# A change to a kernel

A Trainium2 kernel in raw Bass. Each change is traced through the code before it is run; then its result is given, and at the end why.

## The inputs

From the reference program:

~~~python
kernel_name = 'mk_gnn_resnorm_d4_gnn_r8_260f5a'
~~~

The reference program's inputs, by name, type and shape:

~~~text
x: float32 [1250, 512]
src: int32 [21250]
dst: int32 [21250]
edge_attr_4: float32 [21250, 4]
edge_attr_8: float32 [21250, 8]
L0_gnn_W_gat: float32 [512, 512]
L0_gnn_att_src: float32 [8, 64]
L0_gnn_att_dst: float32 [8, 64]
L0_gnn_gat_bias: float32 [512]
L0_gnn_bn_gamma: float32 [512]
L0_gnn_bn_beta: float32 [512]
L0_gnn_W_skip: float32 [512, 512]
L0_gnn_b_skip: float32 [512]
L1_gnn_W_up0: float32 [128, 128]
L1_gnn_W_up1: float32 [128, 128]
L1_gnn_W_mlp1: float32 [8, 64]
L1_gnn_W_mlp2: float32 [64, 64]
L1_gnn_W_mlp3: float32 [64, 64]
L1_gnn_W_mlp4: float32 [64, 512]
L1_gnn_W_out0: float32 [256, 128]
L1_gnn_W_out1: float32 [256, 128]
L2_gnn_W: float32 [512, 512]
L2_gnn_a: float32 [1024, 1]
L2_gnn_base_w: float32 [512, 512]
L2_gnn_spline_w: float32 [512, 512, 8]
L3_gnn_w: float32 [512, 1024]
~~~

## The kernel

This version passes the check below. Parts that the changes do not touch are left out, as marked.

~~~python
import numpy as np
import concourse.bass as bass
from concourse import mybir
from contextlib import ExitStack
N, D, E = 1250, 512, 21250
H, C = 8, 64
MUL, HID = 128, 64
NP, NB = 125, 10
KT = D // 128
EC = E // NP
GT = 4
GS = GT * 128
G = (E + NB * (GS - 1)) // GS
G += G % 2
RW = 16
R_DL, R_SRCF, R_SRCI, R_Y, R_F = 0, 1, 2, 4, 8
# ... lines 17 to 19 left out
SB = 10
ROUNDS = EC // SB
# ... lines 22 to 32 left out
        self.eng, self.sem, self.n, self.i, self.per, self.at = eng, sem, 0, None, 0, 0
    def link(self, ins):
        ins.then_inc(self.sem, 1)
        self.at += 1
        if self.i is None:
            self.n, self.at = self.n + self.at, 0
            self.eng.wait_ge(self.sem, self.n)
        else:
            self.eng.wait_ge(self.sem, self.i * self.per + (self.n + self.at))
# ... lines 42 to 46 left out
        self.i, self.per, self.at = i, per, 0
# ... lines 48 to 50 left out
        self.i, self.at = None, 0
def build(nc, a, out):
    f32, i32, u32 = mybir.dt.float32, mybir.dt.int32, mybir.dt.uint32
    f32r = mybir.dt.float32r
    bf16, f16, u16 = mybir.dt.bfloat16, mybir.dt.float16, mybir.dt.uint16
    ALU = mybir.AluOpType
    ACT = mybir.ActivationFunctionType
    X = mybir.AxisListType.X
    ctx = ExitStack()
    with ctx:
        def sb(name, shape, dt=f32):
            return ctx.enter_context(nc.sbuf_tensor(name, shape, dt))
        def dram(name, shape, dt=f32):
            return nc.dram_tensor(name, shape, dt, kind="Internal").ap()
        def sem(name):
            return ctx.enter_context(nc.semaphore(name))
        recs = dram("recs", ((G + 2) * GS, RW))
        as_rows = dram("as_rows", (2 * H, N))
        uv_rows = dram("uv_rows", (2 * H, N))
        uv2_rows = dram("uv2_rows", (2, N))
        h3_rows = dram("h3_rows", (G // 2, 128, GS))
        xup = dram("xup", (N, D))
        x_sb = sb("x_sb", [NP, NB, D])
# ... lines 74 to 78 left out
        ident = sb("ident", [128, 128])
        upper = sb("upper", [128, 128])
        ones = sb("ones", [128, 192])
        iota_src = sb("iota_src", [128, N], f16)
# ... lines 83 to 90 left out
        arena = sb("arena", [128, ARENA])
        def at(off, shape, dt=f32):
            size = int(np.prod(shape[1:]))
            words = size if dt in (f32, f32r, i32, u32) else (size + 1) // 2
            assert off + words <= ARENA
            v = arena[:shape[0], off:off + words]
            if dt != f32:
                v = v.bitcast(dt)
            if len(shape) == 3:
                v = v.rearrange("p (a b) -> p a b", a=shape[1])
            if len(shape) == 4:
                v = v.rearrange("p (a b c) -> p a b c", a=shape[1], b=shape[2])
            return v
        PS = ctx.enter_context(nc.psum_tensor("PS", [128, 8, 512], f32))
# ... lines 105 to 109 left out
        srci, dsti = nxt([NP, EC], i32), nxt([NP, EC], i32)
        dstf, blk, posf = (nxt([NP, EC]) for _ in range(3))
        pos = nxt([NP, EC], u32)
        mask, cum = nxt([NP, NB, EC]), nxt([NP, NB, EC])
        a4, a8, rec = nxt([NP, EC, 4]), nxt([NP, EC, 8]), nxt([NP, EC, RW])
# ... lines 115 to 117 left out
        tot, base = nxt([NP, NB]), nxt([NP, NB])
# ... lines 119 to 122 left out
        b_skip_b = at(12000, [NP, D])
        xT = at(13000, [128, KT, N])
        w_gat, w_skip = at(18000, [128, KT, D]), at(20048, [128, KT, D])
        att_b = at(22096, [128, 2, D])
        h_sb = at(23120, [NP, NB, D])
        wa = sb("wa", [128, KT, 2 * H])
        sc = sb("sc", [NP, NB, 2 * H])
        rows16 = cnt_s[0:2 * H, 0:2, :].rearrange("p a n -> p (a n)").bitcast(f32)
        mx1 = sb("mx1", [NP, NB])
        mxh = sb("mxh", [NP, H, NB])
        uv = sb("uv", [NP, NB, 2 * H])
        c8 = sb("c8", [NP, 2, NB])
        c2 = sb("c2", [NP, 2, NB])
# ... lines 136 to 149 stand in the diff
        uvrow_sb = at(8000, [2 * H, N])
        UV = at(0, [NP, 2, 2, N])
        wt = at(5000, [NP, WR, N])
# ... lines 153 to 177 left out
        gidx = sb("gidx", [128, 2, GT], u32)
        gslot = sb("gslot", [128, 2, GT * RW])
        P50 = at(0, [NP, NB, N])
# ... lines 181 to 187 stand in the diff
        st_b = at(10800, [NP, N])
        nomask2 = at(12100, [NP, NB, N], bf16)
# ... lines 190 to 195 stand in the diff
        sv, sa, sbb, sa2, sb2 = (at(o, [128, KT * HB * NP]) for o in (10000, 16600, 19100, 21600, 24100))
        cen = sb("cen", [128, NSPL])
        cslot = sb("cslot", [128, 2])
        w_l3 = at(0, [128, 2 * KT, D])
        cnt50 = at(4100, [NP, NB, N])
        z_sb = at(16700, [NP, NB, D])
# ... lines 202 to 213 left out
        s_cnt_flushed = sem("s_cnt_flushed")
        s_cnt_left = sem("s_cnt_left")
        s_cnt_ps = sem("s_cnt_ps")
# ... lines 217 to 221 left out
        s_cols_cp = sem("s_cols_cp")
        s_cols_ps = sem("s_cols_ps")
# ... lines 224 to 227 left out
        s_dve_chain = sem("s_dve_chain")
# ... lines 229 to 246 left out
        s_h_cp = sem("s_h_cp")
        s_h_ps = sem("s_h_ps")
# ... lines 249 to 252 left out
        s_l2_agg = sem("s_l2_agg")
        s_l2_cp = sem("s_l2_cp")
        s_ln_sd = sem("s_ln_sd")
        s_ln_var = sem("s_ln_var")
        s_max_stage = sem("s_max_stage")
# ... lines 258 to 262 left out
        s_nslot_ok = sem("s_nslot_ok")
        s_o_cp = sem("s_o_cp")
        s_o_ps = sem("s_o_ps")
        s_oh_ok = sem("s_oh_ok")
        s_oha_ok = sem("s_oha_ok")
        s_out_done = sem("s_out_done")
# ... lines 269 to 287 stand in the diff
        s_rrow_ok = sem("s_rrow_ok")
        s_sa_ok = sem("s_sa_ok")
        s_scat_done = sem("s_scat_done")
        s_scattered0 = sem("s_scattered0")
        s_scattered1 = sem("s_scattered1")
# ... lines 293 to 298 stand in the diff
        s_st_ps = sem("s_st_ps")
        s_staged = sem("s_staged")
        s_sv_ok = sem("s_sv_ok")
# ... lines 302 to 318 left out
        s_wa_ok = sem("s_wa_ok")
        s_wdiag_zero = sem("s_wdiag_zero")
        s_wg_in = sem("s_wg_in")
        s_wk_in = sem("s_wk_in")
        s_wl2_in = sem("s_wl2_in")
# ... lines 324 to 329 left out
        s_x_in = sem("s_x_in")
# ... lines 331 to 337 left out
        s_xt_cp = sem("s_xt_cp")
        s_xt_ps = sem("s_xt_ps")
# ... lines 340 to 352 left out
        def kview(w):
            return w.rearrange("(k p) n -> p k n", p=128)
# ... lines 355 to 357 left out
        def _(sp):
            sp.dma_start(dsti, a["dst"].rearrange("(p e) -> p e", p=NP)).then_inc(s_dst_in, 16)
# ... lines 360 to 367 left out
            sp.dma_start(x_sb[:], a["x"].rearrange("(b p) n -> p b n", p=NP)).then_inc(s_x_in, 16)
            sp.dma_start(w_gat, kview(a["L0_gnn_W_gat"])).then_inc(s_wg_in, 16)
            sp.dma_start(att_b[:, 0, :], bass_row(a["L0_gnn_att_src"].rearrange("h c -> (h c)"), 128)).then_inc(s_wg_in, 16)
            sp.dma_start(att_b[:, 1, :], bass_row(a["L0_gnn_att_dst"].rearrange("h c -> (h c)"), 128)).then_inc(s_wg_in, 16)
            sp.dma_start(w_skip, kview(a["L0_gnn_W_skip"])).then_inc(s_wk_in, 16)
            sp.dma_start(b_skip_b, bass_row(a["L0_gnn_b_skip"], NP)).then_inc(s_wk_in, 16)
            sp.wait_ge(s_wdiag_zero, 1)
            for q in range(2):
                sp.dma_start(w_m1[q * 8:q * 8 + 8, q * HID:(q + 1) * HID], a["L1_gnn_W_mlp1"]).then_inc(s_wm_in, 16)
                sp.dma_start(w_m2[q * HID:(q + 1) * HID, q * HID:(q + 1) * HID], a["L1_gnn_W_mlp2"]).then_inc(s_wm_in, 16)
# ... lines 378 to 395 stand in the diff
                for par in range(2):
# ... lines 397 to 406 stand in the diff
                    for q in range(2):
                        sp.dma_start(UV[:, par, q, :], uv_rows[bass.ds(i * 2 + (par + q * H), 1), :].to_broadcast([NP, N]))\
                          .then_inc(s_uv_in0 if par == 0 else s_uv_in1, 16)
            sp.wait_ge(s_norm_ok, H // 2 + 1)
# ... lines 411 to 414 left out
            sp.dma_start(w_o0, kview(a["L1_gnn_W_out0"])).then_inc(s_w1_in, 16)
            sp.dma_start(w_o1, kview(a["L1_gnn_W_out1"])).then_inc(s_w1_in, 16)
# ... lines 417 to 431 left out
            with sp.Fori(0, G // 2 - 1) as i:
                for par in range(2):
                    sp.wait_ge(s_h3_ok, i * 2 + (par + 1))
                    load_h3(i + 1, par)
# ... lines 436 to 443 stand in the diff
            spl = a["spline_wT"].rearrange("q (k p) n -> q p k n", p=128)
            for half in range(2):
                sp.wait_ge(s_sp_free, 10 * half + 1)
                sp.dma_start(w_sp[:, 0, :].rearrange("p (k n) -> p k n", k=KT), kview(a["base_wT"])).then_inc(s_wsp_in0, 16)
                with sp.Fori(0, NSPL // 2) as i:
# ... lines 449 to 456 left out
            sp.dma_start(w_l3, kview(a["w_l3T"])).then_inc(s_wl3_in, 16)
            for b in range(NB):
                sp.wait_ge(s_x_ok, 3 * NB + b + 1)
                sp.dma_start(out[b * NP:(b + 1) * NP, :], x_sb[:, b, :]).then_inc(s_out_done, 16)
            sp.wait_ge(s_out_done, 16 * NB)
        @block.gpsimd
        def _(pool):
# ... lines 464 to 482 left out
            pool.wait_ge(s_rec_ok, 1)
            def scatter_round(j, sl, n_staged, n_out):
# ... lines 485 to 489 left out
                pool.tensor_copy(stage_rec[:, sl, :, :], rec[:, bass.ds(j * SB, SB), :]).then_inc(s_staged, 1)
                pool.wait_ge(s_staged, n_staged)
                pool.nop(nofuse=True)
                for k in range(SB):
                    pool.indirect_dma_start(out=recs, out_offset=bass.IndirectOffsetOnAxis(stage_pos[:, sl, k:k + 1], 0),
# ... lines 495 to 497 left out
            scatter_round(2, 0, 3, 16 * SB)
            with pool.Fori(0, (ROUNDS - 3) // 2) as j:
# ... lines 500 to 510 stand in the diff
                    for hf in range(2):
                        ins = pool.tensor_copy(fsl[:, q, :, hf * 8:hf * 8 + 8],
                                               rec_sb[:, bass.ds(i * 4 + (2 * q + hf), 1), :]
                                               .rearrange("p a (t k) -> p (a t) k", k=RW)[:, :, R_F:R_F + 8])
# ... lines 515 to 548 left out
        def _(pe):
            t = nc.tensor
            def transposes(src, ready, done, copied, banks, copied0=0):
                for b in range(NB):
                    if ready is not None:
                        pe.wait_ge(*ready(b))
                    if b >= 2:
                        pe.wait_ge(copied, copied0 + b - 1)
                    for k in range(KT):
                        ins = t.transpose(PS[:, banks[b % 2], k * 128:k * 128 + NP], src(b, k), ident[:NP, :NP])
                    ins.then_inc(done, 1)
            def node_product(lhs, rhs, nk, done, copied, banks, cols=D):
                for b in range(NB):
                    if b >= 2:
                        pe.wait_ge(copied, b - 1)
                    for k in range(nk):
                        ins = t.matmul(PS[:NP, banks[b % 2], 0:cols], lhs(b, k), rhs(k), start=(k == 0), stop=(k == nk - 1))
                    ins.then_inc(done, 1)
            def blk_of(v):
                return lambda b, k: v[:, k, b * NP:(b + 1) * NP]
            def rows_product(w, nr, xt, done, b0):
                for q in range(3):
                    n0, n1 = q * 512, min(N, (q + 1) * 512)
                    for k in range(KT):
                        ins = t.matmul(PS[:nr, b0 + q, 0:n1 - n0], w[:, k, 0:nr], xt[:, k, n0:n1], start=(k == 0), stop=(k == KT - 1))
                    ins.then_inc(done, 1)
            def cols_product(w, nr, xt, done, bank):
                for b in range(NB):
                    for k in range(KT):
                        ins = t.matmul(PS[:NP, bank, b * nr:(b + 1) * nr], xt[:, k, b * NP:(b + 1) * NP], w[:, k, 0:nr],
                                       start=(k == 0), stop=(k == KT - 1))
                ins.then_inc(done, 1)
            def uv_transposes(src, nr, done, b0):
                for b in range(NB):
                    ins = t.transpose(PS[:nr, b0 + b // 4, (b % 4) * NP:(b % 4 + 1) * NP], src[:, b, 0:nr], ident[:NP, :NP])
                ins.then_inc(done, 1)
# ... lines 585 to 616 stand in the diff
                if b >= 2:
                    pe.wait_ge(s_cnts_cp, b - 1)
                for j in range(NB):
                    ins = t.transpose(PS[:NP, 3 * (b % 2) + j // 4, (j % 4) * NP:(j % 4 + 1) * NP],
                                      cnt_f[:, b % 2, j * NP:(j + 1) * NP], ident[:NP, :NP])
# ... lines 622 to 630 left out
            def edge_layer(l, w, n, n3):
                for q in range(2):
                    if l == 0:
                        pe.wait_ge(s_ft_cp, n + (q + 1))
                    else:
                        pe.wait_ge(s_hid_ok, n3 + (2 * (l - 1) + q + 1))
                    t.matmul(PS[:, 4 + q, :], w[:], fT[:, q, :] if l == 0 else hid[:, q, l - 1, :], start=True, stop=True)\
                        .then_inc(s_mlp_ps, 1)
            def edge_layers(n, n3, ahead):
# ... lines 640 to 644 left out
                for q in range(2):
                    pe.wait_ge(s_hid_ok, n3 + (4 + q + 1))
# ... lines 647 to 654 left out
            with pe.Fori(0, H // 2) as i:
                for par in range(2):
                    pe.wait_ge(s_hs_ok, i * 2 + (par + 1))
                    pe.wait_ge(s_head_free, i * 2 + (par + 1))
                    for sblk in range(NB):
                        pe.wait_ge(s_p_ok, i * (2 * NB) + (par * NB + sblk + 1))
                        for q in range(3):
                            n0, n1 = q * 512, min(N, (q + 1) * 512)
# ... lines 663 to 764 left out
            def agg_part(w, b0, k):
                for q in range(3):
                    n0, n1 = q * 512, min(N, (q + 1) * 512)
                    ins = t.matmul(PS[:, b0 + q, 0:n1 - n0], w, P50[:, k, n0:n1], start=(k == 0), stop=(k == NB - 1))
                return ins
            def x_feat(k, f):
                return x_sb[:, k, f * 128:(f + 1) * 128]
            for k in range(NB):
                pe.wait_ge(s_p2_ok, k + 1)
                for f in range(2):
# ... lines 775 to 785 stand in the diff
                        ins = t.matmul(PS[:NP, b, :], basis[:, slot, (k * HB + b) * NP:(k * HB + b + 1) * NP],
                                       w_sp[:, slot, k * D:(k + 1) * D], start=(first and k == 0), stop=(last and k == KT - 1),
# ... lines 788 to 836 left out
        def _(act):
            A = nc.scalar.activation
            def ln_sqrt(layer, b):
                act.wait_ge(s_ln_var, (layer - 1) * NB + b + 1)
                A(rstd[:, b:b + 1], mv[:, b, 1:2], ACT.Sqrt, bias=epsc[:NP, :]).then_inc(s_ln_sd, 1)
            def evac_T(dst, done, copied, banks, layer=0, then=None):
                if layer:
                    ln_sqrt(layer, 0)
                for b in range(NB):
                    if layer and b + 1 < NB:
                        ln_sqrt(layer, b + 1)
                    act.wait_ge(done, b + 1)
                    A(dst[:, :, b * NP:(b + 1) * NP],
                      PS[:, banks[b % 2], :].rearrange("p (k n) -> p k n", k=KT)[:, :, 0:NP], ACT.Copy).then_inc(copied, 1)
                    if then and b >= 1:
                        then(b - 1)
                if then:
                    then(NB - 1)
            def evac_rows(dst, nr, done, copied, b0):
                for q in range(3):
                    n0, n1 = q * 512, min(N, (q + 1) * 512)
                    act.wait_ge(done, q + 1)
                    A(dst[:, n0:n1], PS[:nr, b0 + q, 0:n1 - n0], ACT.Copy).then_inc(copied, 1)
            def evac_uv(dst, nr, b0, ok, done):
                act.wait_ge(done, 1)
                for q in range(3):
# ... lines 863 to 878 stand in the diff
                A(oh_dst[:, par * GT + GT - 1, 0:NP], ohtmp[:], ACT.Relu, scale=-1.0, bias=1.0).then_inc(s_oha_ok, 1)
                act.wait_ge(s_oha_ok, n)
            def counts_out(par, n):
                act.wait_ge(s_cnt_ps, n + 2)
# ... lines 883 to 894 stand in the diff
            for b in range(NB):
                act.wait_ge(s_cntt_ps, b + 1)
                for q in range(3):
                    j0, j1 = 4 * q, min(NB, 4 * q + 4)
                    ins = A(cnt_s[:, j0:j1, b * NP:(b + 1) * NP],
# ... lines 900 to 903 left out
            def feat_in(n):
                for q in range(2):
                    act.wait_ge(s_ft_ps, n + (q + 3))
                    A(fT[:, q, :], PS[:16, 6 + q, :], ACT.Copy).then_inc(s_ft_cp, 1)
            def edge_silu(n, n3, n8, ahead):
                for l in range(3):
                    if l == 2 and ahead:
                        feat_in(n + 2)
                    for q in range(2):
                        act.wait_ge(s_mlp_ps, n3 + (2 * l + q + 1))
                        if l == 2:
                            act.wait_ge(s_h3_out0 if q == 0 else s_h3_out1, n8 + 16)
                        A(hid[:, q, l, :], PS[:, 4 + q, :], ACT.Silu, scale=sc0 if l == 0 else sc1).then_inc(s_hid_ok, 1)
                for q in range(2):
                    act.wait_ge(s_hid_ok, n3 + (4 + q + 1))
# ... lines 919 to 926 left out
            act.sem_inc(s_mlp_done, 2)
# ... lines 928 to 938 left out
            def next_features(h, par):
                act.wait_ge(s_pv_done, h * NB + WR)
                c0 = (1 - par) * 2 * C
# ... lines 942 to 1005 left out
            def x2_in(b):
                act.wait_ge(s_xt2_ps, b + 1)
                A(xT2[:, :, b * NP:(b + 1) * NP],
                  PS[:, 6 + b % 2, :].rearrange("p (k n) -> p k n", k=KT)[:, :, 0:NP], ACT.Copy).then_inc(s_xt2_cp, 1)
# ... lines 1010 to 1031 left out
            A(sc[:, :, 0:2], PS[:NP, 3, 0:NB * 2].rearrange("p (b n) -> p b n", n=2), ACT.Copy).then_inc(s_cols2_cp, 1)
            evac_uv(uvrow2, 2, 0, s_uvrow2_ok, s_uvt2_ps)
            for k in range(NB):
                act.wait_ge(s_t2_ok, k + 1)
# ... lines 1036 to 1043 stand in the diff
                av = aggT[:, :, half * HW:(half + 1) * HW]
                def as3(v):
                    return v.rearrange("p (k n) -> p k n", k=KT)
                act.wait_ge(s_aggT_ok, half + 1)
                act.wait_ge(s_sp_free, 10 * half + 1)
                A(as3(basis[:, 0, :]), av, ACT.Silu).then_inc(s_silu_ok, 1)
                with act.Fori(0, NSPL // 2) as i:
                    for par in range(2):
                        act.wait_ge(s_cslot_ok, i * 2 + (8 * half + par + 1))
                        A(as3(sv), av, ACT.Abs, scale=KAPPA / STEP, bias=cslot[:, par:par + 1]).then_inc(s_sv_ok, 1)
                        act.wait_ge(s_sa_ok, i * 4 + (16 * half + 2 * par + 1))
                        A(sa2, sa, ACT.Square).then_inc(s_sq2_ok, 1)
                        act.wait_ge(s_sa_ok, i * 4 + (16 * half + 2 * par + 2))
                        A(sb2, sbb, ACT.Square).then_inc(s_sq2_ok, 1)
            def z_out(b):
                act.wait_ge(s_z_ps, b + 1)
                A(z_sb[:, b, :], PS[:NP, 5 + b % 2, :], ACT.Copy).then_inc(s_z_cp, 1)
# ... lines 1061 to 1064 left out
        def _(dve):
# ... lines 1066 to 1083 left out
            v.tensor_copy(tot, cum[:, :, EC - 1]).then_inc(s_tot_ok, 1)
            dve.wait_ge(s_rec_in, 48)
            v.scalar_tensor_tensor(rec[:, :, R_DL], blk, float(-NP), dstf, ALU.mult, ALU.add)
            v.tensor_copy(rec[:, :, R_SRCF], srci)
            v.tensor_copy(rec[:, :, R_SRCI].bitcast(i32), srci)
# ... lines 1089 to 1095 stand in the diff
            link(v.tensor_tensor_scan(gend, ones[:, :NB], ngf, 0.0, ALU.mult, ALU.add))
# ... lines 1097 to 1137 stand in the diff
            dve.sem_inc(s_h3_out0, 16)
# ... lines 1139 to 1152 stand in the diff
                dve.wait_ge(s_cnt_left, ps_count + 2)
                dve.wait_ge(s_cnt_flushed, ps_count + 1)
                dstv = cnt_d[:, bass.ds(bv * N, N)]
# ... lines 1156 to 1165 stand in the diff
            cd = cnt_d[:].rearrange("p (b n) -> p b n", n=N)
            for b in range(NB):
                if b >= 2:
                    dve.wait_ge(s_cntt_ps, b - 1)
                v.tensor_copy(cnt_f[:, b % 2, :], cd[:, b, :]).then_inc(s_cntf_ok, 1)
# ... lines 1171 to 1185 left out
            dve.sem_inc(s_asb_free, 2)
            dve.sem_inc(s_max_stage, 1)
            with dve.Fori(0, H // 2) as i:
                ch.enter(i, 2 * NB)
                for par in range(2):
# ... lines 1191 to 1196 left out
                    v.tensor_copy(mxh[:, bass.ds(i * 2 + par, 1), :].rearrange("p a b -> p (a b)"), mx1[:]).then_inc(s_asb_free, 1)
                    dve.wait_ge(s_asb_free, i * 2 + (par + 3))
            ch.leave(H // 2)
            dve.wait_ge(s_asb_free, 2 + H)
            dve.sem_inc(s_max_stage, 1)
# ... lines 1202 to 1211 left out
            softmax_terms(H, sc[:, :, H:2 * H], sc[:, :, 0:H].rearrange("p b h -> p h b"),
                          mxh[:].rearrange("p h b -> p b h"), False)
            dve.sem_inc(s_uv_ok, 1)
            dve.sem_inc(s_uv_free, 2)
# ... lines 1216 to 1221 stand in the diff
                v.scalar_tensor_tensor(dst, e, 1.0, cm, ALU.min, ALU.mult).then_inc(ok, 1)
            def first_step(h, i, par, sblk):
                if sblk == 0:
                    v.tensor_copy(c8[:, par, :], sc8[:, bass.ds(h, 1), :].rearrange("p a b -> p (a b)"))
                    link(v.tensor_copy(c2[:, par, :], sc2[:, bass.ds(h, 1), :].rearrange("p a b -> p (a b)")))
# ... lines 1227 to 1229 left out
            def recip(i):
# ... lines 1231 to 1234 left out
                v.tensor_tensor(o_i, o_i, rrow, ALU.mult).then_inc(s_norm_ok, 1)
            def dve_head(h, i, par, last=False, rec=None):
                for sblk in range(NB):
# ... lines 1238 to 1243 left out
                    if sblk + LEAD == NB:
                        dve.wait_ge(s_t_ok, h * NB + NB)
                        dve.sem_inc(s_uv_free, 1)
# ... lines 1247 to 1283 left out
            def layernorm(layer, add, had=0):
                n0 = (layer - 1) * NB
# ... lines 1286 to 1355 left out
            dve.sem_inc(s_h3_ok, 1)
# ... lines 1357 to 1362 left out
            dve.sem_inc(s_acc_done, 1)
            oscale = SILU2 * HID ** -0.5 * (2 * MUL) ** -0.5 / 10.0
            def add2(b):
# ... lines 1366 to 1368 left out
                v.scalar_tensor_tensor(xv, PS[:NP, 4 + b % 2, MUL:D].rearrange("p (m u) -> p m u", m=3), oscale, xv,
                                       ALU.mult, ALU.add).then_inc(s_y1_cp, 1)
                dve.wait_ge(s_y1_cp, b + 1)
            layernorm(2, add2)
            v.tensor_copy(w_rep, wa2[:, :, 1:2].to_broadcast([128, KT, NP])).then_inc(s_wrep_ok, 1)
# ... lines 1374 to 1379 left out
            link(v.scalar_tensor_tensor(mx1[:], mx1[:], 0.5 * NEG, mx1[:], ALU.is_gt, ALU.mult))
            dve.wait_ge(s_cols2_cp, 1)
            softmax_terms(1, sc[:, :, 0:1], sc[:, :, 1:2].rearrange("p b h -> p h b"), mx1[:].unsqueeze(2), True)
            v.tensor_copy(c8[:, 0, :], sc8[:, 0, :])
            link(v.tensor_copy(c2[:, 0, :], sc2[:, 0, :]))
# ... lines 1385 to 1400 stand in the diff
            for half in range(2):
                cols = slice(half * HB * NP, (half + 1) * HB * NP)
                v.tensor_tensor(aggT[:, :, cols], aggr[:, :, cols],
                                rden2[:, cols].unsqueeze(1).to_broadcast([128, KT, HB * NP]), ALU.mult).then_inc(s_aggT_ok, 1)
            dve.wait_ge(s_aggT_ok, 2)
            for half in range(2):
                with dve.Fori(0, NSPL // 2) as i:
                    ch.enter(i, 4)
                    for par in range(2):
                        slot = 1 - par
                        v.tensor_copy(cslot[:, par:par + 1], cen[:, bass.ds(i * 2 + par, 1)]).then_inc(s_cslot_ok, 1)
# ... lines 1412 to 1419 left out
                        v.scalar_tensor_tensor(basis[:, slot, :], sb2, 4.0, sa2, ALU.mult, ALU.subtract).then_inc(s_basis_ok, 1)
                ch.leave(NSPL // 2)
                dve.wait_ge(s_sp_free, 9 * half + 11)
                if half == 0:
                    for b in range(HB):
                        v.tensor_tensor(x_sb[:, b, :], x_sb[:, b, :], PS[:NP, b, :], ALU.add).then_inc(s_y2_cp, 1)
# ... lines 1426 to 1428 left out
            def add3(b):
                v.tensor_tensor(x_sb[:, b, :], x_sb[:, b, :], PS[:NP, b - HB, :], ALU.add).then_inc(s_y2_cp, 1)
# ... lines 1431 to 1469 left out
~~~

## The check

Each version is built for the chip and then run in the instruction-level simulator with its race detector on. The run must end, and the outputs must be finite and agree with the reference within bounds. A version can fail by a data race, a semaphore race, a deadlock, NaN or inf, wrong values, a read of memory that it has not written, or a refusal by the build. The simulator fills memory that was never written with NaN and refuses most reads of bytes that still belong to an earlier tile. The race detector takes semaphore waits and drains, with what follows from them, as order. Queue order serves between TensorE's matmuls and transposes, except in the row-tile case below; on another engine it does not order a compute instruction's write after an earlier compute instruction's read, whatever the distance. It also counts as data races, when nothing orders them, two engines on one PSUM bank and 32-partition quadrant, reads included; two matmuls from different row tiles of one tiling mode into one bank and quadrant; and two Pool instructions in which different Q7 cores both read or both write the same 16 partitions, the cores being counted from each operand's start partition. A wait on an engine's compute instruction covers its earlier compute instructions. Most reads of SBUF or PSUM bytes last written under another tensor's name are refused, padding included.

## Change 1, to the kernel above

~~~diff
--- before.py
+++ after.py
@@ -136,14 +136,22 @@
         sc8 = sb("sc8", [NP, H, NB])
         sc2 = sb("sc2", [NP, H, NB])
         rden = sb("rden", [NP, NB])
-        oh_src = at(0, [128, 2 * GT, N], bf16)
-        oh_dst = at(5000, [128, 2 * GT, NP + 1], bf16)
-        cnt_f = at(5600, [NP, 2, N])
+        NT = G * GT
+        tile_i, lane_i = dsti, blk.bitcast(i32)
+        tile_f, lane_f = dstf, posf
+        dl1 = at(5800, [NP, EC])
+        lane_src = at(1020, [NP, 2 * SB, 128], f16)
+        lane_dl = at(2300, [NP, 2 * SB, 128], f16)
+        tile_oh = at(3580, [NP, 2 * SB, NT], f16)
+        srt = sb("srt", [128, 2, NT])
+        oh_src = at(1020, [128, 2 * GT, N], bf16)
+        oh_dst = at(11000, [128, 2 * GT, NP + 1], bf16)
+        cnt_f = at(1020, [NP, 2, N])
         rec_sb = at(9300, [128, G + 2, GT * RW])
-        pslot = sb("pslot", [128, 2, GT * RW])
+        pslot = sb("pslot", [128, 2, 2 * GT])
         nslot = sb("nslot", [128, 2])
         ohtmp = sb("ohtmp", [128, NP])
-        cnt_ev = at(5600, [NP, 2, N], u16)
+        cnt_ev = at(28300, [NP, 2, N], u16)
         nomask = at(13000, [NP, NB, N], bf16)
         as_b = at(2000, [NP, 2, N])
         junk = at(4600, [NP, 2, N], bf16)
@@ -181,7 +189,7 @@
         UV2 = at(12500, [NP, 2, N])
         t2, e2 = at(15000, [NP, 2, N]), at(17500, [NP, 2, N])
         wa2 = sb("wa2", [128, KT, 2])
-        w_l2, a_b, tmp2 = at(18000, [128, KT, D]), at(22096, [128, 2, D]), at(20048, [128, D])
+        w_l2, a_b, tmp2 = at(13000, [128, KT, D]), at(15048, [128, 2, D]), at(16072, [128, D])
         xT2 = at(20440, [128, KT, N])
         w_rep = at(0, [128, KT, NP])
         uvrow2 = at(9500, [2, N])
@@ -190,6 +198,7 @@
         junk2 = at(18800, [NP, 2, N], bf16)
         aggr = at(16600, [128, KT, N])
         rden2 = at(21700, [128, N])
+        Psum = at(25500, [NP, N])
         aggT = at(0, [128, KT, N])
         basis = at(5000, [128, 2, KT * HB * NP])
         w_sp = at(12500, [128, 2, KT * D])
@@ -269,19 +278,19 @@
         s_p2_ok = sem("s_p2_ok")
         s_p3_ok = sem("s_p3_ok")
         s_p_ok = sem("s_p_ok")
-        s_prefix_cp = sem("s_prefix_cp")
-        s_prefix_ps = sem("s_prefix_ps")
+        s_order_cp = sem("s_order_cp")
+        s_order_ps = sem("s_order_ps")
         s_prod_ok = sem("s_prod_ok")
         s_pslot_ok = sem("s_pslot_ok")
         s_pv_done = sem("s_pv_done")
         s_q_ok = sem("s_q_ok")
         s_qa_ok = sem("s_qa_ok")
         s_y_ok = sem("s_y_ok")
+        s_psum_ok = sem("s_psum_ok")
         s_rec_in = sem("s_rec_in")
         s_rec_ok = sem("s_rec_ok")
         s_recs_clear = sem("s_recs_clear")
         s_recs_in = sem("s_recs_in")
-        s_rows2_out = sem("s_rows2_out")
         s_rows_cp = sem("s_rows_cp")
         s_rows_out = sem("s_rows_out")
         s_rows_ps = sem("s_rows_ps")
@@ -293,6 +302,7 @@
         s_silu_ok = sem("s_silu_ok")
         s_skip_cp = sem("s_skip_cp")
         s_skip_ps = sem("s_skip_ps")
+        s_sort_ok = sem("s_sort_ok")
         s_sp_free = sem("s_sp_free")
         s_sq2_ok = sem("s_sq2_ok")
         s_st_ok = sem("s_st_ok")
@@ -378,18 +388,12 @@
                 sp.dma_start(w_m3[q * HID:(q + 1) * HID, q * HID:(q + 1) * HID], a["L1_gnn_W_mlp3"]).then_inc(s_wm_in, 16)
             for q, name in enumerate(("L0_gnn_gat_bias", "L0_gnn_bn_gamma", "L0_gnn_bn_beta")):
                 sp.dma_start(bnp[:, q, :], a[name]).then_inc(s_bn_in, 16)
-            sp.wait_ge(s_h_ps, NB)
-            sp.wait_ge(s_wa_ok, 1)
-            sp.dma_start(w_l2, kview(a["L2_gnn_W"])).then_inc(s_wl2_in, 16)
-            av = a["L2_gnn_a"].rearrange("(q n) k -> q (n k)", q=2)
-            for q in range(2):
-                sp.dma_start(a_b[:, q, :], av[q:q + 1, :].to_broadcast([128, D])).then_inc(s_wl2_in, 16)
+            sp.wait_ge(s_rows_cp, 3)
+            sp.dma_start(as_rows, rows16).then_inc(s_rows_out, 16)
+            sp.wait_ge(s_cnt_flushed, G + 2)
             sp.wait_ge(s_scattered0, 16 * SB * (ROUNDS // 2 + 1))
             sp.wait_ge(s_scattered1, 16 * SB * (ROUNDS // 2))
-            sp.wait_ge(s_wa_ok, 2)
             sp.dma_start(rec_sb[:], recs.rearrange("(g p t) k -> p g (t k)", p=128, t=GT)).then_inc(s_recs_in, 16)
-            sp.wait_ge(s_rows_cp, 3)
-            sp.dma_start(as_rows, rows16).then_inc(s_rows_out, 16)
             sp.wait_ge(s_rows_out, 16)
             sp.wait_ge(s_max_stage, 1)
             with sp.Fori(0, H // 2) as i:
@@ -397,10 +401,14 @@
                     sp.wait_ge(s_asb_free, i * 2 + (par + 1))
                     sp.dma_start(as_b[:, par, :], as_rows[bass.ds(i * 2 + par, 1), :].to_broadcast([NP, N]))\
                       .then_inc(s_asb_in0 if par == 0 else s_asb_in1, 16)
+            sp.wait_ge(s_max_stage, 2)
+            sp.dma_start(w_l2, kview(a["L2_gnn_W"])).then_inc(s_wl2_in, 16)
+            av = a["L2_gnn_a"].rearrange("(q n) k -> q (n k)", q=2)
+            for q in range(2):
+                sp.dma_start(a_b[:, q, :], av[q:q + 1, :].to_broadcast([128, D])).then_inc(s_wl2_in, 16)
             sp.wait_ge(s_uvrow_ok, 1)
             sp.dma_start(uv_rows, uvrow_sb).then_inc(s_rows_out, 16)
             sp.wait_ge(s_rows_out, 32)
-            sp.wait_ge(s_max_stage, 2)
             with sp.Fori(0, H // 2) as i:
                 for par in range(2):
                     sp.wait_ge(s_uv_free, i * 2 + (par + 1))
@@ -436,8 +444,8 @@
                     sp.wait_ge(s_gidx_ok, i * 2 + (par + 1))
                     load_recs(i + 1, par)
             sp.wait_ge(s_uvrow2_ok, 1)
-            sp.dma_start(uv2_rows, uvrow2).then_inc(s_rows2_out, 16)
-            sp.wait_ge(s_rows2_out, 16)
+            sp.dma_start(uv2_rows, uvrow2).then_inc(s_rows_out, 16)
+            sp.wait_ge(s_rows_out, 48)
             for q in range(2):
                 sp.dma_start(UV2[:, q, :], uv2_rows[q:q + 1, :].to_broadcast([NP, N])).then_inc(s_uv2_in, 16)
             sp.wait_ge(s_p2_ok, NB)
@@ -500,11 +508,6 @@
                 scatter_round(j * 2 + 3, 1, j * 2 + 4, j * (16 * SB) + 16 * SB)
                 scatter_round(j * 2 + 4, 0, j * 2 + 5, j * (16 * SB) + 2 * 16 * SB)
             pool.wait_ge(s_recs_in, 16)
-            with pool.Fori(0, G // 2) as i:
-                for par in range(2):
-                    pool.wait_ge(s_cnt_ps, i * 2 + (par + 1))
-                    pool.tensor_copy(pslot[:, par, :], rec_sb[:, bass.ds(i * 2 + par, 1), :].rearrange("p a k -> p (a k)"))\
-                        .then_inc(s_pslot_ok, 1)
             with pool.Fori(0, G // 4) as i:
                 for q in range(2):
                     pool.wait_ge(s_ft_ps, i * 2 + (q + 1))
@@ -585,32 +588,74 @@
             pe.wait_ge(s_consts, 1)
             pe.wait_ge(s_tot_ok, 1)
             t.matmul(PS[:NP, 5, 0:NB], upper[:NP, :NP], tot, start=True, stop=True)
-            t.matmul(PS[:, 5, 16:16 + NB], ones[:NP, 0:128], tot, start=True, stop=True).then_inc(s_prefix_ps, 1)
-            pe.wait_ge(s_x_in, 16)
-            transposes(lambda b, k: x_sb[:, b, k * 128:(k + 1) * 128], None, s_xt_ps, s_xt_cp, (6, 7))
-            pe.wait_ge(s_wg_in, 48)
-            pe.wait_ge(s_xt_cp, NB)
-            node_product(blk_of(xT), lambda k: w_gat[:, k, :], KT, s_h_ps, s_h_cp, (6, 7))
-            pe.wait_ge(s_wa_ok, 1)
-            rows_product(wa, 2 * H, xT, s_rows_ps, 0)
-            cols_product(wa, 2 * H, xT, s_cols_ps, 3)
+            t.matmul(PS[:, 5, 16:16 + NB], ones[:NP, 0:128], tot, start=True, stop=True).then_inc(s_order_ps, 1)
+            def sort_batch(j):
+                pe.wait_ge(s_sort_ok, j + 1)
+                for n in range(SB):
+                    r = (j % 2) * SB + n
+                    for q, lane in enumerate((lane_src, lane_dl)):
+                        ins = t.matmul(PS[:, q, 0:NT], lane[:, r, :], tile_oh[:, r, :],
+                                       start=(j == 0 and n == 0), stop=(j == ROUNDS - 1 and n == SB - 1))
+                ins.then_inc(s_order_ps, 1)
+            def x_block(b):
+                if b == 0:
+                    pe.wait_ge(s_order_cp, 1)
+                    pe.wait_ge(s_x_in, 16)
+                if b >= 2:
+                    pe.wait_ge(s_xt_cp, b - 1)
+                for k in range(KT):
+                    ins = t.transpose(PS[:, 4 + b % 2, k * 128:k * 128 + NP], x_sb[:, b, k * 128:(k + 1) * 128], ident[:NP, :NP])
+                ins.then_inc(s_xt_ps, 1)
+            def node_block(b, w, done, copied):
+                if b >= 2:
+                    pe.wait_ge(copied, b - 1)
+                for k in range(KT):
+                    ins = t.matmul(PS[:NP, 6 + b % 2, :], xT[:, k, b * NP:(b + 1) * NP], w[:, k, :], start=(k == 0), stop=(k == KT - 1))
+                ins.then_inc(done, 1)
+            def row_part(q):
+                if q == 0:
+                    pe.wait_ge(s_wa_ok, 1)
+                if q == 2:
+                    pe.wait_ge(s_rows_cp, 1)
+                n0, n1 = q * 512, min(N, (q + 1) * 512)
+                for k in range(KT):
+                    ins = t.matmul(PS[:2 * H, 2 + q % 2, 0:n1 - n0], wa[:, k, :], xT[:, k, n0:n1], start=(k == 0), stop=(k == KT - 1))
+                ins.then_inc(s_rows_ps, 1)
+            for j in range(ROUNDS):
+                sort_batch(j)
+                b = j - 4
+                if 0 <= b < NB:
+                    x_block(b)
+                if 1 <= b <= NB:
+                    pe.wait_ge(s_xt_cp, b)
+                    if b == 1:
+                        pe.wait_ge(s_wg_in, 48)
+                    node_block(b - 1, w_gat, s_h_ps, s_h_cp)
+                if j >= ROUNDS - 2:
+                    row_part(j - (ROUNDS - 2))
+            row_part(2)
+            cols_product(wa, 2 * H, xT, s_cols_ps, 4)
             pe.wait_ge(s_wk_in, 32)
             pe.wait_ge(s_h_cp, NB)
-            node_product(blk_of(xT), lambda k: w_skip[:, k, :], KT, s_skip_ps, s_skip_cp, (6, 7))
             pe.wait_ge(s_rows_cp, 3)
             pe.wait_ge(s_cols_cp, 1)
-            pe.wait_ge(s_prefix_cp, 1)
-            with pe.Fori(0, G // 2) as i:
-                for par in range(2):
-                    pe.wait_ge(s_oh_ok, i * 2 + (par + 1))
-                    pe.wait_ge(s_oha_ok, i * 2 + (par + 1))
-                    pe.wait_ge(s_cnt_left, i * 2 + (par + 1))
-                    for k in range(GT):
-                        for q in range(3):
-                            n0, n1 = q * 512, min(N, (q + 1) * 512)
-                            ins = t.matmul(PS[:NP, 3 * par + q, 0:n1 - n0], oh_dst[:, par * GT + k, 0:NP],
-                                           oh_src[:, par * GT + k, n0:n1], start=(k == 0), stop=(k == GT - 1))
-                    ins.then_inc(s_cnt_ps, 1)
+            pe.wait_ge(s_order_cp, 3)
+            def count_groups(g0, pairs):
+                with pe.Fori(0, pairs) as i:
+                    for par in range(2):
+                        pe.wait_ge(s_oh_ok, i * 2 + (g0 + par + 1))
+                        pe.wait_ge(s_oha_ok, i * 2 + (g0 + par + 1))
+                        pe.wait_ge(s_cnt_left, i * 2 + (g0 + par + 1))
+                        for k in range(GT):
+                            for q in range(3):
+                                n0, n1 = q * 512, min(N, (q + 1) * 512)
+                                ins = t.matmul(PS[:NP, 3 * par + q, 0:n1 - n0], oh_dst[:, par * GT + k, 0:NP],
+                                               oh_src[:, par * GT + k, n0:n1], start=(k == 0), stop=(k == GT - 1))
+                        ins.then_inc(s_cnt_ps, 1)
+            for b in range(NB):
+                count_groups(4 * b, 2)
+                node_block(b, w_skip, s_skip_ps, s_skip_cp)
+            count_groups(4 * NB, G // 2 - 2 * NB)
             pe.wait_ge(s_cnt_flushed, G + 2)
             for b in range(NB):
                 pe.wait_ge(s_cntf_ok, b + 1)
@@ -775,11 +820,20 @@
                     ins = agg_part(x_feat(k, f), 3 * f, k)
                     if k == NB - 1:
                         ins.then_inc(s_l2_agg, 1)
-            for n, (b0, f) in enumerate(((0, 2), (3, None), (0, 3))):
-                pe.wait_ge(s_l2_cp, n + 1)
+            def all_parts(f, b0):
                 for k in range(NB):
-                    ins = agg_part(ones[:NP, 0:128] if f is None else x_feat(k, f), b0, k)
+                    ins = agg_part(x_feat(k, f), b0, k)
                 ins.then_inc(s_l2_agg, 1)
+            pe.wait_ge(s_l2_cp, 1)
+            pe.wait_ge(s_psum_ok, NB - 1)
+            for q in range(3):
+                n0, n1 = q * 512, min(N, (q + 1) * 512)
+                ins = t.matmul(PS[:, q, 0:n1 - n0], ones[:NP, 0:128], Psum[:, n0:n1], start=True, stop=True)
+            ins.then_inc(s_l2_agg, 1)
+            pe.wait_ge(s_l2_cp, 2)
+            all_parts(2, 3)
+            pe.wait_ge(s_psum_ok, NB)
+            all_parts(3, 0)
             def spline_step(slot, first, last):
                 for b in range(HB):
                     for k in range(KT):
@@ -863,16 +917,27 @@
                     n0, n1 = q * 4 * NP, min(N, (q + 1) * 4 * NP)
                     ins = A(dst[:, n0:n1], PS[:nr, b0 + q, 0:n1 - n0], ACT.Copy)
                 ins.then_inc(ok, 1)
-            evac_T(xT, s_xt_ps, s_xt_cp, (6, 7))
-            for b in range(NB):
-                act.wait_ge(s_h_ps, b + 1)
-                A(h_sb[:, b, :], PS[:NP, 6 + b % 2, :], ACT.Copy).then_inc(s_h_cp, 1)
-            evac_rows(rows16, 2 * H, s_rows_ps, s_rows_cp, 0)
+            for b in range(NB + 1):
+                if b < NB:
+                    act.wait_ge(s_xt_ps, b + 1)
+                    A(xT[:, :, b * NP:(b + 1) * NP],
+                      PS[:, 4 + b % 2, :].rearrange("p (k n) -> p k n", k=KT)[:, :, 0:NP], ACT.Copy).then_inc(s_xt_cp, 1)
+                if b >= 1:
+                    act.wait_ge(s_h_ps, b)
+                    A(h_sb[:, b - 1, :], PS[:NP, 6 + (b - 1) % 2, :], ACT.Copy).then_inc(s_h_cp, 1)
+            for q in range(3):
+                n0, n1 = q * 512, min(N, (q + 1) * 512)
+                act.wait_ge(s_rows_ps, q + 1)
+                A(rows16[:, n0:n1], PS[:2 * H, 2 + q % 2, 0:n1 - n0], ACT.Copy).then_inc(s_rows_cp, 1)
             act.wait_ge(s_cols_ps, 1)
-            A(sc[:].rearrange("p b n -> p (b n)"), PS[:NP, 3, 0:NB * 2 * H], ACT.Copy).then_inc(s_cols_cp, 1)
-            def last_onehot(par, n, n3):
+            A(sc[:].rearrange("p b n -> p (b n)"), PS[:NP, 4, 0:NB * 2 * H], ACT.Copy).then_inc(s_cols_cp, 1)
+            act.wait_ge(s_order_cp, 3)
+            def last_onehot(par, g, n, n3):
+                act.wait_ge(s_cnt_ps, n)
+                A(pslot[:, par, :].rearrange("p (q t) -> p q t", q=2), srt[:, :, bass.ds(g * GT, GT)], ACT.Copy)\
+                    .then_inc(s_pslot_ok, 1)
                 act.wait_ge(s_pslot_ok, n)
-                A(nslot[:, par:par + 1], pslot[:, par, 3 * RW + R_DL:3 * RW + R_DL + 1], ACT.Copy, scale=-1.0).then_inc(s_nslot_ok, 1)
+                A(nslot[:, par:par + 1], pslot[:, par, 2 * GT - 1:2 * GT], ACT.Copy, scale=-1.0).then_inc(s_nslot_ok, 1)
                 act.wait_ge(s_nslot_ok, n3 + 1)
                 A(ohtmp[:], iota_dst[:], ACT.Abs, bias=nslot[:, par:par + 1]).then_inc(s_nslot_ok, 1)
                 act.wait_ge(s_nslot_ok, n3 + 2)
@@ -883,12 +948,12 @@
                 act.wait_ge(s_cnt_flushed, n)
                 psv = PS[:NP, 3 * par:3 * par + 3, :].rearrange("p a n -> p (a n)")[:, 0:N]
                 A(cnt_ev[:, par, :], psv, ACT.Copy).then_inc(s_cnt_left, 1)
-            last_onehot(0, 1, 0)
-            last_onehot(1, 2, 2)
+            last_onehot(0, 0, 1, 0)
+            last_onehot(1, 1, 2, 2)
             with act.Fori(0, G // 2 - 1) as i:
                 for par in range(2):
                     counts_out(par, i * 2 + (par + 1))
-                    last_onehot(par, i * 2 + (par + 3), i * 4 + (2 * par + 4))
+                    last_onehot(par, i * 2 + (par + 2), i * 2 + (par + 3), i * 4 + (2 * par + 4))
             counts_out(0, G - 1)
             counts_out(1, G)
             act.wait_ge(s_rows_out, 16)
@@ -1036,8 +1101,8 @@
                 if k >= 2:
                     act.wait_ge(s_p2_ok, k - 1)
                 A(e2[:, k % 2, :], t2[:, k % 2, :], ACT.Exp, bias=c2[:, 0, k:k + 1]).then_inc(s_e2_ok, 1)
-            for n, (b0, f) in enumerate(((0, 0), (3, 1), (0, 2), (0, 3))):
-                act.wait_ge(s_l2_agg, n + 1 if f < 3 else 5)
+            for b0, f, done in ((0, 0, 1), (3, 1, 2), (3, 2, 4), (0, 3, 5)):
+                act.wait_ge(s_l2_agg, done)
                 A(aggr[:, f, :], PS[:, b0:b0 + 3, :].rearrange("p a n -> p (a n)")[:, 0:N], ACT.Copy).then_inc(s_l2_cp, 1)
             HW = HB * NP
             for half in range(2):
@@ -1089,7 +1154,7 @@
             v.memset(rec[:, :, 3], 0.0)
             v.tensor_copy(rec[:, :, R_Y:R_Y + 4], a4)
             v.tensor_copy(rec[:, :, R_F:R_F + 8], a8)
-            dve.wait_ge(s_prefix_ps, 1)
+            dve.wait_ge(s_order_ps, 1)
             link(v.tensor_scalar(ngi, PS[:, 5, 16:16 + NB], float(GS - 1), None, ALU.add))
             link(v.tensor_scalar(ngi, ngi, GS.bit_length() - 1, None, ALU.arith_shift_right))
             link(v.tensor_copy(ngf, ngi))
@@ -1097,41 +1162,47 @@
             link(v.tensor_tensor(gbase, gend, ngf, ALU.subtract))
             link(v.tensor_scalar(ngf, gbase, float(GS), -1.0, ALU.mult, ALU.add))
             ins = v.tensor_tensor(base, PS[:NP, 5, 0:NB], ngf[:NP], ALU.add)
-            ins.then_inc(s_prefix_cp, 1)
-            dve.wait_ge(s_prefix_cp, 1)
+            ins.then_inc(s_order_cp, 1)
+            dve.wait_ge(s_order_cp, 1)
             for b in range(NB):
                 ins = v.scalar_tensor_tensor(cum[:, b, :], cum[:, b, :], base[:, b:b + 1], mask[:, b, :], ALU.add, ALU.mult)
             link(ins)
             link(v.tensor_reduce(posf, cum.rearrange("p b e -> p e b"), X, ALU.add))
             v.tensor_copy(pos, posf).then_inc(s_rec_ok, 1)
+            def gat_vectors():
+                dve.wait_ge(s_wg_in, 48)
+                ptmp = at(12512, [128, 488])
+                for k in range(KT):
+                    for q in range(2):
+                        for hh in range(2):
+                            c0 = hh * 256
+                            link(v.tensor_tensor(ptmp[:, 0:256], w_gat[:, k, c0:c0 + 256], att_b[:, q, c0:c0 + 256], ALU.mult))
+                            link(v.tensor_reduce(wa[:, k, q * H + hh * 4:q * H + hh * 4 + 4],
+                                                 ptmp[:, 0:256].rearrange("p (h c) -> p h c", h=4), X, ALU.add))
+                dve.sem_inc(s_wa_ok, 1)
+            dve.wait_ge(s_rec_ok, 1)
+            link(v.tensor_scalar(tile_i, pos.bitcast(i32), 7, None, ALU.arith_shift_right))
+            link(v.tensor_scalar(lane_i, pos.bitcast(i32), 127, None, ALU.bitwise_and))
+            v.tensor_scalar(dl1, rec[:, :, R_DL], 1.0, None, ALU.add)
+            v.tensor_copy(tile_f, tile_i)
+            link(v.tensor_copy(lane_f, lane_i))
+            for j in range(ROUNDS):
+                if j >= 2:
+                    dve.wait_ge(s_order_ps, j)
+                for n in range(SB):
+                    r, c = (j % 2) * SB + n, j * SB + n
+                    lane = lane_f[:, c:c + 1]
+                    v.tensor_scalar(lane_src[:, r, :], iota_src[:NP, 0:128], lane, rec[:, c, R_SRCF:R_SRCF + 1], ALU.is_equal, ALU.mult)
+                    v.tensor_scalar(lane_dl[:, r, :], iota_src[:NP, 0:128], lane, dl1[:, c:c + 1], ALU.is_equal, ALU.mult)
+                    ins = v.tensor_scalar(tile_oh[:, r, :], iota_src[:NP, 0:NT], tile_f[:, c:c + 1], None, ALU.is_equal)
+                ins.then_inc(s_sort_ok, 1)
+                if j == 8:
+                    gat_vectors()
             v.memset(gbf, 0.0)
             link(v.tensor_copy(gf, gi))
             for b in range(1, NB):
                 link(v.scalar_tensor_tensor(gbf, gf, gbase[0:1, b:b + 1], gbf, ALU.is_ge, ALU.add))
             link(v.tensor_copy(gblk[:], gbf))
-            dve.wait_ge(s_wg_in, 48)
-            ptmp = at(12512, [128, 488])
-            for k in range(KT):
-                for q in range(2):
-                    for hh in range(2):
-                        c0 = hh * 256
-                        link(v.tensor_tensor(ptmp[:, 0:256], w_gat[:, k, c0:c0 + 256], att_b[:, q, c0:c0 + 256], ALU.mult))
-                        link(v.tensor_reduce(wa[:, k, q * H + hh * 4:q * H + hh * 4 + 4],
-                                             ptmp[:, 0:256].rearrange("p (h c) -> p h c", h=4), X, ALU.add))
-            dve.sem_inc(s_wa_ok, 1)
-            dve.wait_ge(s_wk_in, 32)
-            for b in range(NB):
-                dve.wait_ge(s_skip_ps, b + 1)
-                ins = v.tensor_tensor(x_sb[:, b, :], x_sb[:, b, :], PS[:NP, 6 + b % 2, :], ALU.add)
-                ins.then_inc(s_skip_cp, 1)
-                dve.wait_ge(s_skip_cp, b + 1)
-                v.tensor_tensor(x_sb[:, b, :], x_sb[:, b, :], b_skip_b, ALU.add)
-            dve.wait_ge(s_wl2_in, 48)
-            for k in range(KT):
-                for q in range(2):
-                    link(v.tensor_tensor(tmp2, w_l2[:, k, :], a_b[:, q, :], ALU.mult))
-                    link(v.tensor_reduce(wa2[:, k, q:q + 1], tmp2, X, ALU.add))
-            dve.sem_inc(s_wa_ok, 1)
             dve.sem_inc(s_cnt_flushed, 2)
             dve.sem_inc(s_cnt_ps, 2)
             dve.sem_inc(s_cnt_left, 2)
@@ -1139,14 +1210,16 @@
             dve.sem_inc(s_h3_out1, 16)
             dve.sem_inc(s_ft_ps, 2)
             link(v.memset(cnt_d[:], 0))
-            dve.wait_ge(s_recs_in, 16)
+            dve.wait_ge(s_order_ps, ROUNDS + 1)
+            v.tensor_copy(srt[:, 0, :], PS[:, 0, 0:NT]).then_inc(s_order_cp, 1)
+            v.tensor_scalar(srt[:, 1, :], PS[:, 1, 0:NT], -1.0, None, ALU.add).then_inc(s_order_cp, 1)
+            dve.wait_ge(s_order_cp, 3)
             def onehots(g, par):
                 dve.wait_ge(s_pslot_ok, g + 1)
                 for k in range(GT):
-                    r = pslot[:, par, k * RW:(k + 1) * RW]
                     if k < GT - 1:
-                        v.tensor_scalar(oh_dst[:, par * GT + k, 0:NP], iota_src[:, 0:NP], r[:, R_DL:R_DL + 1], None, ALU.is_equal)
-                    ins = v.tensor_scalar(oh_src[:, par * GT + k, :], iota_src[:], r[:, R_SRCF:R_SRCF + 1], None, ALU.is_equal)
+                        v.tensor_scalar(oh_dst[:, par * GT + k, 0:NP], iota_src[:, 0:NP], pslot[:, par, GT + k:GT + k + 1], None, ALU.is_equal)
+                    ins = v.tensor_scalar(oh_src[:, par * GT + k, :], iota_src[:], pslot[:, par, k:k + 1], None, ALU.is_equal)
                 ins.then_inc(s_oh_ok, 1)
             def flush_counts(g, par, ps_count):
                 bv = dve.value_load(gblk[0:1, bass.ds(g, 1)], min_val=0, max_val=NB - 1)
@@ -1156,10 +1229,25 @@
                 v.tensor_tensor(dstv, cnt_ev[:, par, :], dstv, ALU.add).then_inc(s_cnt_flushed, 1)
             onehots(0, 0)
             onehots(1, 1)
-            with dve.Fori(0, G // 2 - 1) as i:
-                for par in range(2):
-                    onehots(i * 2 + (2 + par), par)
-                    flush_counts(i * 2 + par, par, i * 2 + (par + 1))
+            def skip_add(b):
+                if b == 0:
+                    dve.wait_ge(s_wk_in, 32)
+                dve.wait_ge(s_skip_ps, b + 1)
+                v.tensor_tensor(x_sb[:, b, :], x_sb[:, b, :], PS[:NP, 6 + b % 2, :], ALU.add).then_inc(s_skip_cp, 1)
+                dve.wait_ge(s_skip_cp, b + 1)
+                v.tensor_tensor(x_sb[:, b, :], x_sb[:, b, :], b_skip_b, ALU.add)
+            def count_groups(g0, pairs):
+                with dve.Fori(0, pairs) as i:
+                    for par in range(2):
+                        onehots(i * 2 + (g0 + 2 + par), par)
+                        flush_counts(i * 2 + (g0 + par), par, i * 2 + (g0 + par + 1))
+            for b in range(NB):
+                count_groups(4 * b, 2)
+                if b >= 1:
+                    skip_add(b - 1)
+            count_groups(4 * NB, 1)
+            skip_add(NB - 1)
+            count_groups(4 * NB + 2, G // 2 - 2 - 2 * NB)
             flush_counts(G - 2, 0, G - 1)
             flush_counts(G - 1, 1, G)
             dve.wait_ge(s_cnt_flushed, G + 2)
@@ -1216,6 +1304,12 @@
             dve.sem_inc(s_head_free, 2)
             dve.sem_inc(s_norm_ok, 1)
             dve.sem_inc(s_pv_done, WR)
+            dve.wait_ge(s_wl2_in, 48)
+            for k in range(KT):
+                for q in range(2):
+                    link(v.tensor_tensor(tmp2, w_l2[:, k, :], a_b[:, q, :], ALU.mult))
+                    link(v.tensor_reduce(wa2[:, k, q:q + 1], tmp2, X, ALU.add))
+            dve.sem_inc(s_wa_ok, 1)
             def t_tile(dst, U, V, cc, ok):
                 v.scalar_tensor_tensor(dst, U, cc, V, ALU.add, ALU.max).then_inc(ok, 1)
             def p_tile(dst, e, cm, ok):
@@ -1385,16 +1479,26 @@
             dve.sem_inc(s_uv2_ok, 1)
             dve.sem_inc(s_sp_free, 2)
             dve.wait_ge(s_uv2_in, 32)
+            def add_tile(j):
+                dve.wait_ge(s_p2_ok, j + 1)
+                if j >= 2:
+                    dve.wait_ge(s_psum_ok, j - 1)
+                v.tensor_tensor(Psum, P50[:, 0, :] if j == 1 else Psum, P50[:, j, :], ALU.add).then_inc(s_psum_ok, 1)
             for k in range(NB + 1):
                 if k < NB:
                     t_tile(t2[:, k % 2, :], UV2[:, 0, :], UV2[:, 1, :], c8[:, 0, k:k + 1], s_t2_ok)
                 if k >= 1:
                     dve.wait_ge(s_e2_ok, k)
                     p_tile(P50[:, k - 1, :], e2[:, (k - 1) % 2, :], cd[:, k - 1, :], s_p2_ok)
+                if k >= 3:
+                    add_tile(k - 2)
+            add_tile(NB - 1)
             link(v.tensor_reduce(deg[:], cd, X, ALU.add))
             link(v.tensor_scalar(cen[:], cen[:], -KAPPA, KAPPA * (1.0 + 1.0 / STEP), ALU.mult, ALU.add))
-            dve.wait_ge(s_l2_agg, 4)
-            link(v.tensor_scalar(rden2, PS[:, 3:6, :].rearrange("p a n -> p (a n)")[:, 0:N], 0.5, None, ALU.max))
+            dve.wait_ge(s_l2_agg, 3)
+            ins = v.tensor_scalar(rden2, PS[:, 0:3, :].rearrange("p a n -> p (a n)")[:, 0:N], 0.5, None, ALU.max)
+            ins.then_inc(s_psum_ok, 1)
+            dve.wait_ge(s_psum_ok, NB)
             link(v.reciprocal(rden2, rden2))
             dve.wait_ge(s_l2_agg, 5)
             dve.wait_ge(s_l2_cp, KT)
~~~

### Trace

Step 1, the hunks in order.
- Buffers: adds `lane_src`, `lane_dl`, `tile_oh`, `dl1`, `srt` and aliases on `dsti`, `blk`, `dstf`, `posf`. Moves `oh_src`, `oh_dst`, `cnt_f`, `cnt_ev`. `pslot` becomes [128, 2, 8].
- `w_l2`, `a_b`, `tmp2` move to 13000..16584; `Psum` is added at 25500..26750.
- Semaphores: prefix renamed to order; `s_psum_ok` and `s_sort_ok` added; `s_rows2_out` folded into `s_rows_out`.
- SP: `rec_sb` is loaded after the counts, `w_l2` after the max stage, and the third row wait is 48.
- Pool: the pslot loop goes.
- PE: sort batches in banks 0 and 1, transposes in 4/5, node products in 6/7, rows in 2/3, cols in 4; counts are split around the skip products; L2 sums go through `Psum`.
- ACT: x and h evacuations merged, pslot copy, new L2 bank order.
- DVE: sort operands, `srt`, split counts, `skip_add`, moved wa2 product, `add_tile`.

Step 2, constants. E=21250, GS=512: (21250+5110)//512=51, made even: G=52, NT=208, EC=170, ROUNDS=17. 208 fp32 columns fit one bank.

Step 3, does the on-chip sort give the same groups? Position p goes to tile p>>7 and lane p&127. Group g reads tiles 4g..4g+3, so p//512=g. The order inside a group differs from the DRAM one, but counts are sums. Each slot receives at most one edge; f16 holds 0..1249 exactly. Empty slots give src 0 and dl 0-1=-1, which matches no column, and `relu(1-|x+1|)` is 0 for x≥0. Values hold.

Step 4, the aliases. `tile_i` overwrites `dsti` and `lane_i` overwrites `blk`, whose printed DVE readers precede several `link` waits. `lane_f` overwrites `posf`, read by the copy that raises `s_rec_ok`; `dve.wait_ge(s_rec_ok, 1)` closes it. `dl1` and `tile_f` have no link of their own, but the link on `lane_f` covers earlier DVE work. Pool's `pos` and `rec` are not written.

Step 5, arena bytes. Six [NP,170] words tiles take 1020 words if `nxt` starts at 0 (that line is left out), mask and cum reach 4420, a4 5100, a8 6460, rec 9180. `lane_src` 1020..2300, `lane_dl` ..3580, `tile_oh` 20*208/2=2080 ..5660, `dl1` 5800..5970: all on dead mask, cum, a4, a8. `oh_src` is 5000 words, 1020..6020, below rec while scattering continues. `oh_dst` 11000..11504 lies under `rec_sb` (9300..12756), as does `b_skip_b` at 12000. `sp.wait_ge(s_cnt_flushed, G + 2)` comes after the last flush, hence after PE's last read of `oh_dst` and the last `skip_add`. `cnt_ev` 28300..29550 starts past `h_sb` (28240); ARENA's value is left out.

Step 6, sort handshake. The prefix raises `s_order_ps` to 1 and batch j to j+2. DVE at j=2 waits 2, batch 0 done; at j=9 waits 9, batch 7; at j=16 waits 16, batch 14: same slot each time. The final wait is 18, all 17 batches. Only j=0,n=0 has start in each of banks 0 and 1, and nothing else enters those banks meanwhile, so the has_written bits are safe; the Trainium skill's PSUM page clears one bank only.

Step 7, PE against ACT. x_block(0) waits `s_order_cp` 1, so DVE has left bank 5. j=4: transpose 0. j=5: transpose 1, wait xt_cp 1, product 0. j=7: transpose 3 into bank 5 waits xt_cp 2; product 2 into bank 6 waits h_cp 1. ACT alternates x block b and h block b-1, in the order PE supplies them. j=14: xt_cp 10, product 9 with h_cp 8. row_part at j=15 waits `s_wa_ok`, raised after DVE's j=8 batch, so no cycle. Row part 2 reuses bank 2 after rows_cp 1. Cols uses bank 4, last read by x block 8, covered by xt_cp 10. Counts start after rows_cp 3, cols_cp 1 and order_cp 3, which frees banks 0 to 5.

Step 8, counts. PE does 10*4+6*2=52 groups. DVE flushes 40+2+8, then 50 and 51; onehots reach 51. ACT for group g waits cnt_ps g+1, that is group g-2 done, given the initial 2. This also orders the overwrite of `pslot` after DVE's reads, through `s_oh_ok` and PE, and DVE's overwrite of `oh_src` through `s_pslot_ok`. ACT's own read is behind its `s_pslot_ok`/`s_nslot_ok` waits. pslot[7] is dl of k=3; DVE uses 4+k and k. Both fit.

Step 9, can skip and counts lock each other? PE node_block(b) needs `skip_cp` b-1, that is skip_add(b-2), which DVE issues before its groups 4b. PE at b=9 needs skip_add(7), after DVE's groups 36..39; those flushes need PE groups up to 39, already issued. skip_add(9) follows flushes 40 and 41, which PE issues after node_block(9). No cycle. DVE's x_sb write follows PE's transposes through `s_skip_ps`.

Step 10, `cnt_f` at 1020..3520. It covers `oh_src`, dead after cnt_flushed G+2. `as_b` (2000..4500) now overlaps it: is PE's transpose 9 over when SP loads as_b? SP waits `s_max_stage` 1, raised by DVE after lines 1171 to 1185, which are left out. The loop's own last wait is `s_cntt_ps` 8. The old layout had `junk` (4600..5850) over cnt_f slot 0 (5600..6850), so some wait for block 8 must exist there. Whether it reaches 10 is not printed. This stays open but shows no fault.

Step 11, `w_l2` at 13000. It lies under xT and nomask. `sp.wait_ge(s_max_stage, 2)` comes after DVE's last asb_free wait; xT's readers ended through skip_ps. DVE consumes it before its first `t_tile`, with links. Head tiles in the left-out lines cannot be checked. UV (0..5000) is clear of it.

Step 12, row semaphore. SP waits 16, 32 and 48 one after another before each next increment, so each value has one cause. ACT's wait for 16 is met by the as_rows DMA alone.

Step 13, Pool. Its pslot producer is replaced by ACT. Its first `rec_sb` read still follows `s_recs_in` 16. SP's earlier waits, among them those on `s_rows_cp`, the scatter and the counts, do not need `rec_sb` now.

Step 14, L2. add_tile runs j=1..8 inside the loop (k=3..10) and 9 after: nine increments. Each j≥2 waits j-1, so Psum's read-after-write is held; j=1 reads P50[0] and P50[1] behind p2_ok 2. PE waits 9 and writes banks 0-2 after l2_cp 1: l2_agg 3. f=2 into 3-5 after l2_cp 2: agg 4. DVE reads 0-2, psum_ok 10, then f=3 into 0-2: agg 5. ACT waits 1, 2, 4, 5 on matching banks; l2_cp ends at 4=KT. Psum clears xT2 (ends 25440). `sb2` (24100..26600) overlaps it, but is written only after aggT, behind l2_agg 5.

Step 15, legality. DVE reads PSUM with a single tensor input and writes SBUF; scalars are fp32 [P,1]; shift and mask run int32 to int32, and the mixed values are converted by copies. PE takes f16 with f16. Nothing here breaks a rule.

Step 16, weighing. No printed line shows a fault. The riskiest new access is SP's `as_b` load over `cnt_f`, closed only by the wait ahead of `s_max_stage` that is not printed; next is `rec_sb` over `oh_dst` and `b_skip_b`, closed by `sp.wait_ge(s_cnt_flushed, G + 2)`. The forecast is that the version passes, with a data race as the main alternative.

Verdict before the run: it passes the check (chance of passing: 77 in 100).

### Result

The version passed the check. It also gave the right result on a Trainium2 chip.

## Why change 1 passed

A near version failed with a data race:

~~~text
RaceCondition: Single-core race (core 0)
READ(arena) without proper synchronization with prior op WRITE(arena) which is DVE instruction #59, but this READ is only synchronized with DVE instructions through #58.
Prior Instruction I-4477 : DVE TensorCopy wait:S[s_dve_chain]>=20 out=[dt.uint32@arena_set+850:[[29550, 125], [1, 170]]] in=[dt.float32@arena_set+680:[[29550, 125], [1, 170]]]  update:S[s_rec_ok]++1
[cut]
~~~

From that version to this one:

~~~diff
--- before.py
+++ after.py
@@ -1181,4 +1181,5 @@
                                                  ptmp[:, 0:256].rearrange("p (h c) -> p h c", h=4), X, ALU.add))
                 dve.sem_inc(s_wa_ok, 1)
+            dve.wait_ge(s_rec_ok, 1)
             link(v.tensor_scalar(tile_i, pos.bitcast(i32), 7, None, ALU.arith_shift_right))
             link(v.tensor_scalar(lane_i, pos.bitcast(i32), 127, None, ALU.bitwise_and))
~~~

It holds because the new sort code opens with a wait before its first use of `pos`. `v.tensor_copy(pos, posf).then_inc(s_rec_ok, 1)` writes `pos`, and `tile_i` and `lane_i` are then computed from `pos.bitcast(i32)` on the same engine. Both are DVE instructions, and the copy raises `s_rec_ok` only; it is not a `link`. `dve.wait_ge(s_rec_ok, 1)` supplies the missing order.

The near version lacks just that line. Its message names the prior write: DVE TensorCopy, output at arena+850, input at arena+680, update `s_rec_ok`. From the printed order, six tiles of 170 words starting at 0 put `posf` at 680 and `pos` at 850. The reader's id is cut; it is likely the `tile_i` shift, the first read of `pos` there. "only synchronized with DVE instructions through #58" shows that the preceding chain wait did not cover the copy, #59.

The deciding rule is the message's: a read needs synchronization with the prior write even on one engine. The Trainium skill's VectorE page agrees: the DRAIN does not make a same-engine read after a write safe, and a semaphore does. The near version on a chip: not run.

The trace in hindsight. Step 4 quoted the deciding wait, but credited it only with the `posf` overwrite; the read of `pos` by `tile_i`, the fault of the near version, was not named. Step 9 is false in "needs skip_add(7), after DVE's groups 36..39": DVE issues `skip_add(7)` in trip b=8, after groups 32..35, so flushes to 35 suffice; the absence of a cycle stands. Step 5 rested on the left-out `nxt` start and ARENA: offsets 680 and 850 confirm the start at 0, and the row step 29550 equals the end of `cnt_ev`. Step 10 guessed at a left-out wait; the pass settles that `as_b` over `cnt_f` raised no race in the simulator. Step 11 left the head tiles open, and the pass settles them likewise.

To carry over. When a change adds a reader on VectorE of a tile that previously only another engine read, check that a wait on VectorE covers its producing instruction, or, if VectorE is the producer, that an explicit drain stands between; a neighbouring chain wait covers only the instructions up to its own link.
